# Index staging for the indirect DMAs, the queue and schedule of the dense layer-norm stores, and the order of the edge inputs

A Trainium2 kernel in raw Bass, reviewed for correctness before it was run.

## The reference

~~~python
import numpy as np
import jax
import jax.numpy as jnp
def _softmax(x, axis=-1):
    return jax.nn.softmax(x, axis=axis)
def _gelu(x):
    return jax.nn.gelu(x, approximate=True)
def _silu(x):
    return jax.nn.silu(x)
def _sigmoid(x):
    return jax.nn.sigmoid(x)
def _layernorm(x, axis=-1, eps=1e-05):
    m = jnp.mean(x, axis=axis, keepdims=True)
    v = jnp.var(x, axis=axis, keepdims=True)
    return (x - m) / jnp.sqrt(v + eps)
def _scatter_add(tgt, idx, src, axis=0):
    return tgt.at[idx].add(src)
def _segment_sum(src, seg, n):
    return jax.ops.segment_sum(src, seg, n)
kernel_name = 'mk_gnn_resnorm_d1_gnn_r32_07c37c'
def setup_inputs(seed: int=0):
    np.random.seed(seed)
    _w = jnp.asarray
    def _rec_inputs():
        import jax
        import jax.numpy as jnp
        _gk = jax.random.key(seed)
        x = -0.000202 + 1 * jax.random.normal(jax.random.fold_in(_gk, 1), (50000, 128), jnp.float32)
        src = jax.random.randint(jax.random.fold_in(_gk, 2), (25000,), 0, 50000, jnp.int32)
        dst = jnp.minimum((50000 * jax.random.uniform(jax.random.fold_in(_gk, 3), (25000,)) ** 2.0).astype(jnp.int32), 49999)
        _o = jnp.argsort(dst, stable=True)
        src = src[_o]
        dst = dst[_o]
        return (x, src, dst)
    x, src, dst = _rec_inputs()
    def _L0_gnn_setup():
        import jax, jax.numpy as jnp
        import numpy as np
        N, E, D, H = (50000, 25000, 128, 4)
        DH = D // H
        BN_EPS = 1e-05
        key = jax.random.key(seed)
        ks = jax.random.split(key, 16)
        s = 0.02
        inp = {'x': jax.random.normal(ks[0], (N, D), dtype=jnp.float32), 'edge_index': jax.random.randint(ks[1], (2, E), 0, N, dtype=jnp.int64), 'Wk': jax.random.normal(ks[2], (D, D), dtype=jnp.float32) * s, 'bk': jnp.zeros((D,), jnp.float32), 'Wm': jax.random.normal(ks[3], (D, D), dtype=jnp.float32) * s, 'bm': jnp.zeros((D,), jnp.float32), 'Wq': jax.random.normal(ks[4], (D, D), dtype=jnp.float32) * s, 'bq': jnp.zeros((D,), jnp.float32), 'W1': jax.random.normal(ks[5], (D, D), dtype=jnp.float32) * s, 'b1': jnp.zeros((D,), jnp.float32), 'gamma': jnp.ones((D,), jnp.float32), 'beta': jnp.zeros((D,), jnp.float32), 'W2': jax.random.normal(ks[6], (D, D), dtype=jnp.float32) * s, 'b2': jnp.zeros((D,), jnp.float32)}
        return inp
    _L0_gnn_all = _L0_gnn_setup()
    _L0_gnn_in = {k: v for k, v in _L0_gnn_all.items() if k in ('Wk', 'bk', 'Wm', 'bm', 'Wq', 'bq', 'W1', 'b1', 'gamma', 'beta', 'W2', 'b2')}
    del _L0_gnn_all
    return {'x': x, 'src': src, 'dst': dst, 'L0_gnn_Wk': _L0_gnn_in['Wk'], 'L0_gnn_bk': _L0_gnn_in['bk'], 'L0_gnn_Wm': _L0_gnn_in['Wm'], 'L0_gnn_bm': _L0_gnn_in['bm'], 'L0_gnn_Wq': _L0_gnn_in['Wq'], 'L0_gnn_bq': _L0_gnn_in['bq'], 'L0_gnn_W1': _L0_gnn_in['W1'], 'L0_gnn_b1': _L0_gnn_in['b1'], 'L0_gnn_gamma': _L0_gnn_in['gamma'], 'L0_gnn_beta': _L0_gnn_in['beta'], 'L0_gnn_W2': _L0_gnn_in['W2'], 'L0_gnn_b2': _L0_gnn_in['b2']}
def reference(x, src, dst, L0_gnn_Wk, L0_gnn_bk, L0_gnn_Wm, L0_gnn_bm, L0_gnn_Wq, L0_gnn_bq, L0_gnn_W1, L0_gnn_b1, L0_gnn_gamma, L0_gnn_beta, L0_gnn_W2, L0_gnn_b2):
    import jax
    import jax.numpy as jnp
    def _L0_gnn_ref(x, edge_index, Wk, bk, Wm, bm, Wq, bq, W1, b1, gamma, beta, W2, b2):
        import jax, jax.numpy as jnp
        import numpy as np
        N, E, D, H = (50000, 25000, 128, 4)
        DH = D // H
        BN_EPS = 1e-05
        src = edge_index[0]
        dst = edge_index[1]
        x_i = x[dst]
        x_j = x[src]
        key = (x_i @ Wk + bk).reshape(-1, H, DH)
        msg = (x_j @ Wm + bm).reshape(-1, H, DH)
        query = (x_j @ Wq + bq).reshape(-1, H, DH) / jnp.sqrt(jnp.float32(DH))
        scores = jnp.sum(query * key, axis=2)
        smax = jax.ops.segment_max(scores, src, num_segments=N)
        e = jnp.exp(scores - smax[src])
        ssum = jax.ops.segment_sum(e, src, num_segments=N)
        alpha = e / ssum[src]
        cnt = jax.ops.segment_sum(jnp.ones((scores.shape[0],), jnp.float32), src, num_segments=N)
        alpha = alpha * cnt[src][:, None]
        out_e = (msg * alpha[:, :, None]).reshape(-1, D)
        out = jax.ops.segment_sum(out_e, dst, num_segments=N)
        h = out @ W1 + b1
        mean = jnp.mean(h, axis=0)
        var = jnp.var(h, axis=0)
        h = (h - mean) * jax.lax.rsqrt(var + BN_EPS) * gamma + beta
        h = jax.nn.relu(h)
        return h @ W2 + b2
    edge_index = jnp.stack([src, dst])
    x = _layernorm(x + _L0_gnn_ref(x, edge_index, L0_gnn_Wk, L0_gnn_bk, L0_gnn_Wm, L0_gnn_bm, L0_gnn_Wq, L0_gnn_bq, L0_gnn_W1, L0_gnn_b1, L0_gnn_gamma, L0_gnn_beta, L0_gnn_W2, L0_gnn_b2), axis=-1)
    return x
_drawn_inputs = setup_inputs
def setup_inputs(seed=0):
    import zlib
    import numpy as np
    out = dict(_drawn_inputs(seed))
    spreads = {'L0_gnn_bk': (0.0, 0.8),
     'L0_gnn_bm': (0.0, 0.1),
     'L0_gnn_bq': (0.0, 0.8),
     'L0_gnn_b1': (0.0, 0.8),
     'L0_gnn_gamma': (1.0, 0.547),
     'L0_gnn_beta': (0.0, 0.503),
     'L0_gnn_b2': (0.0, 0.1)}
    factors = {'L0_gnn_Wk': 8.0, 'L0_gnn_Wq': 8.0}
    for name, (base, spread) in spreads.items():
        noise = np.random.default_rng([zlib.crc32(name.encode()), seed]).standard_normal(out[name].shape)
        drawn = base * np.exp(spread * noise) if base else spread * noise
        out[name] = jnp.asarray(drawn.astype(out[name].dtype))
    for name, factor in factors.items():
        out[name] = (out[name] * factor).astype(out[name].dtype)
    return out
~~~

## The kernel before

This version passed the check below.

Parts that the change does not touch are left out, as marked.

~~~python
import math
from contextlib import ExitStack
import concourse.bass as bass
from concourse import mybir
F32 = mybir.dt.float32
BF16 = mybir.dt.bfloat16
I32 = mybir.dt.int32
U16 = mybir.dt.uint16
ALU = mybir.AluOpType
ACT = mybir.ActivationFunctionType
AX = mybir.AxisListType
N = 50000
E = 25000
D = 128
H = 4
DH = D // H
EPS = 1e-5
P = 128
TILES = -(-E // P)
U = 7
GROUPS = TILES // U
PAIRS = GROUPS // 2
QUADS = GROUPS // 4
GW = U * P
ROWS = TILES * P
SORT = 256
SR = TILES // 2
LP = E // SORT
NPP = 390
CN = 13
CHUNKS = NPP // CN
RINGD = 6
CW = CN * D
CA = 9
TAIL = N - P * NPP
LOW = -1.0e30
SKIP = 100000
HALF = N // 2
def build(nc, x, src, dst, Wk, bk, Wm, bm, Wq, bq, W1, b1, gamma, beta, W2, b2, y, DEBUG=None):
    ctx = ExitStack()
    with ctx:
        def sb(name, shape, dt=F32):
            return ctx.enter_context(nc.sbuf_tensor(name, shape, dt))
        def sem(name):
            return ctx.enter_context(nc.semaphore(name))
        xdst_d = nc.dram_tensor("xdst_d", [GROUPS, P, GW], F32).ap()
        scores_d = nc.dram_tensor("scores_d", [ROWS, H], F32).ap()
        alpha_d = nc.dram_tensor("alpha_d", [ROWS, H], F32).ap()
        back_d = nc.dram_tensor("back_d", [P * SORT], I32).ap()
        same_d = nc.dram_tensor("same_d", [P * SORT], BF16).ap()
        ident = sb("ident", [P, P])
        down = sb("down", [P, P])
        up = sb("up", [P, P])
        heads = sb("heads", [P, H])
        wk, wq, wm, w1, w2 = (sb(n, [P, D]) for n in ("wk", "wq", "wm", "w1", "w2"))
        bkc, bqc, b1c, gammac, betac = (sb(n, [P, 1]) for n in ("bkc", "bqc", "b1c", "gammac", "betac"))
        bmr = sb("bmr", [P, D])
        b2r = sb("b2r", [P, D])
        epsc = sb("epsc", [P, 1])
        sign_i = sb("sign_i", [P, 2], I32)
        signs = sb("signs", [P, 6])
        turn = sb("turn", [P, 5, SORT])
        place = sb("place", [P, SORT])
        big = sb("big", [P, ROWS])
        dst_i = sb("dst_i", [P, TILES], I32)
        src_i = sb("src_i", [P, TILES], I32)
        out_i = sb("out_i", [P, TILES], I32)
        row_i = sb("row_i", [P, TILES], I32)
        back_i = sb("back_i", [P, TILES], I32)
        stage = sb("stage", [P, 2, U], I32)
        rows = sb("rows", [P, 2, GW])
        ringA = sb("ringA", [P, 2, GW])
        ringB = sb("ringB", [P, 2, GW])
        zring = sb("zring", [P, 4, GW])
        flags = sb("flags", [P, 4, GW + 2], BF16)
        small = sb("small", [P, 2, U * H])
        sc = sb("sc", [P, TILES * H])
        gs = sb("gs", [P, H, TILES])
        sums = sb("sums", [P, 2, GROUPS])
        bn = sb("bn", [P, 12])
        rest = sb("rest", [P, D])
        lnst = sb("lnst", [P, RINGD, CN * 6])
        lnsm = sb("lnsm", [P, RINGD, 8, CN])
        room = sb("room", [P, RINGD * CW])
        used = [0]
        def take(n):
            used[0] += n
            assert used[0] <= RINGD * CW
            return room[:, used[0] - n:used[0]]
        va, vb, t1, t2 = (take(SORT) for _ in range(4))
# ... lines 91 to 93 left out
        later = take(SORT)
        seqno = take(SORT).bitcast(I32)
        way = take(SORT).bitcast(I32)
        same16 = take(SORT // 2).bitcast(BF16)
        raw = take(2 * SORT).bitcast(I32)
        one_i = take(2).bitcast(I32)
        seg = take((H + 1) * SORT)
        fwd = take((H + 1) * SORT)
# ... lines 102 to 106 left out
        carry = take(8)
        xin = [room[:, i * CW:(i + 1) * CW] for i in range(RINGD)]
        PS = [ctx.enter_context(nc.psum_tensor(f"ps{i}", [P, 1024], F32)) for i in range(4)]
        pace = {n: sem(f"pace_{n}") for n in ("sp", "pool", "act", "dve", "pe")}
# ... lines 111 to 121 left out
        marks_out = sem("marks_out")
        kd_in = [sem(f"kd_in{h}") for h in range(2)]
        kd_saved = [sem(f"kd_saved{h}") for h in range(2)]
        kd_turned = sem("kd_turned")
        kx_ready = sem("kx_ready")
        k_made = sem("k_made")
        k_kept = sem("k_kept")
        qs_in = [sem(f"qs_in{h}") for h in range(2)]
        qs_turned = sem("qs_turned")
        qx_ready = sem("qx_ready")
        q_made = sem("q_made")
# ... lines 133 to 171 left out
        def hold(eng, name, s, value):
            if isinstance(value, int):
                if value > 0:
                    eng.wait_ge(s, value)
            else:
                eng.wait_ge(s, value)
                eng.sem_inc(pace[name], 1)
        class Steps:
            def __init__(self, eng, name, s):
                self.eng, self.name, self.sem, self.n, self.local = eng, name, s, 0, 0
            def __call__(self, ins):
                ins.then_inc(self.sem, 1)
                self.local += 1
            def skip(self, n):
                self.settle()
                self.eng.sem_inc(self.sem, n)
                self.local += n
            def until(self, local):
                hold(self.eng, self.name, self.sem, self.n + local)
            def settle(self):
                hold(self.eng, self.name, self.sem, self.n + self.local)
            def loop(self, eng, first, last, body):
                self.n, self.local = self.n + self.local, 0
                start = self.n
                body(first)
                self.settle()
                once = self.local
                self.local = 0
                with eng.Fori(first + 1, last) as i:
                    self.n = start + once + (i - (first + 1)) * once
                    body(i)
                    self.settle()
                    assert self.local == once, (self.local, once)
                self.n, self.local = start + (last - first) * once, 0
        def group(t, g):
            return t[:, bass.ds(g * GW, GW)]
        block = ctx.enter_context(nc.Block())
        @block.sync
        def _(sp):
            sp.wait_ge(raw_clear, 1)
            for a, edges_ in ((0, dst), (SORT, src)):
                sp.dma_start(raw[0:LP, a:a + SORT],
                             edges_[0:LP * SORT].rearrange("(p n) -> p n", p=LP)).then_inc(lists_in, 16)
# ... lines 215 to 223 left out
            sp.dma_start(same_d.rearrange("(p n) -> p n", p=P), same16).then_inc(marks_out, 16)
            def save(i):
                for h in range(2):
                    hold(sp, "sp", kd_in[h], (i + 1) * 16 * U)
                    sp.dma_start(xdst_d[bass.ds(2 * i + h, 1), :, :].rearrange("o p n -> (o p) n"),
                                 rows[:, h, :]).then_inc(kd_saved[h], 16)
            save(0)
            with sp.Fori(1, PAIRS) as i:
                save(i)
            sp.wait_ge(way_ready, 1)
            sp.dma_start(back_d.rearrange("(p n) -> p n", p=P), way).then_inc(back_out, 16)
            sp.wait_ge(back_out, 16)
            sp.dma_start(back_i[:, :], back_d[0:ROWS].rearrange("(p t) -> p t", p=P)).then_inc(back_in, 16)
            sp.wait_ge(s_kept, GROUPS)
            sp.dma_start(scores_d.rearrange("(p t) h -> p (t h)", p=P), sc[:, :]).then_inc(scores_out, 16)
            sp.wait_ge(weights_ready, 1)
            sp.dma_start(alpha_d.rearrange("(p f) h -> p (f h)", p=SR), bwd[0:SR, 0:H * SORT]).then_inc(alpha_out, 16)
            sp.wait_ge(marks_out, 16)
            def load_marks(i):
                for h in range(4):
                    g = 4 * i + h
                    hold(sp, "sp", h_kept, g - 3)
                    sp.dma_start(flags[:, h, 0:GW + 1],
                                 same_d[bass.ds(g * GW, GW + 1)].partition_broadcast(P)).then_inc(f_in[h], 16)
            load_marks(0)
            with sp.Fori(1, QUADS) as i:
                load_marks(i)
            xv = x[0:P * NPP, :].rearrange("(p n) d -> p (n d)", p=P)
            sp.wait_ge(alpha_out, 16)
            def dense(i):
                for k in range(RINGD):
                    hold(sp, "sp", d_out[k], i * 16)
                    sp.dma_start(xin[k], xv[:, bass.ds((RINGD * i + k) * CW, CW)]).then_inc(d_in[k], 16)
            dense(0)
            with sp.Fori(1, CHUNKS // RINGD) as i:
                dense(i)
            sp.wait_ge(d_out[0], 16 * (CHUNKS // RINGD))
            sp.dma_start(xin[0][0:TAIL, 0:D], x[P * NPP:N, :]).then_inc(tail_in, 16)
            def load_rows(i):
                for h in range(4):
                    g = 4 * i + h
                    hold(sp, "sp", e_done, g - 3)
                    sp.dma_start(zring[:, h, :],
                                 xdst_d[bass.ds(g, 1), :, :].rearrange("o p n -> (o p) n")).then_inc(e_in[h], 16)
            load_rows(0)
            with sp.Fori(1, QUADS) as i:
                load_rows(i)
            for k in range(RINGD):
                sp.wait_ge(d_out[k], 16 * (CHUNKS // RINGD))
            sp.wait_ge(tail_out, 16)
            for h in range(2):
                sp.wait_ge(e_out[h], 16 * U * PAIRS)
        @block.gpsimd
        def _(pool):
            step = Steps(pool, "pool", pool_step)
            step(pool.memset(ident[:, :], 0.0))
            step(pool.memset(down[:, :], 0.0))
            step(pool.memset(up[:, :], 0.0))
            step(pool.memset(heads[:, :], 0.0))
            step(pool.memset(turn[:, :, :], 1.0))
            step(pool.memset(signs[:, :], 1.0))
            step(pool.memset(epsc[:, :], EPS))
            step(pool.iota(sign_i[:, 0:1], [[0, 1]], base=0, channel_multiplier=1))
            step(pool.iota(seqno, [[1, SORT]], base=0, channel_multiplier=SORT))
            step(pool.iota(place[:, :].bitcast(I32), [[1, 2], [TILES, P]], base=0, channel_multiplier=2))
            step.settle()
            for m, base in ((ident, 0), (down, 1), (up, -1)):
                step(pool.affine_select(out=m[:, :], in_=m[:, :], compare_op=ALU.not_equal, fill=1.0, base=base,
                                        pattern=[[-1, P]], channel_multiplier=1))
            step.settle()
            for h in range(H):
                step(pool.memset(heads[DH * h:DH * h + DH, h:h + 1], 1.0 / math.sqrt(DH)))
                step.settle()
            for k in range(4):
                w = 2 ** k
                v = turn[:, k, :].rearrange("p (n q) -> p n q", q=4 * w)
                step(pool.memset(v[:, :, w:3 * w], -1.0))
            step(pool.memset(turn[:, 4, :].rearrange("p (n q) -> p n q", q=32)[:, :, 16:32], -1.0))
            step.settle()
            for q in range(4):
                b13, b14 = q & 1, q >> 1
                for col, s in ((1, b13), (2, b14), (3, b13 ^ b14)):
                    if s:
                        step(pool.memset(signs[32 * q:32 * q + 32, col:col + 1], -1.0))
                        step.settle()
            pool.sem_inc(consts, 1)
            def ahead(index, i, h):
                g = 2 * i + h
                step(pool.tensor_copy(stage[:, h, :], index[:, bass.ds(g * U, U)]))
                step.settle()
            def gather(i, h, table, index, out, width, done):
                ahead(index, i, h)
                for k in range(U):
                    pool.indirect_dma_start(
                        out=out[:, h, k * width:(k + 1) * width], out_offset=None, in_=table,
                        in_offset=bass.IndirectOffsetOnAxis(ap=stage[:, h, k:k + 1], axis=0)).then_inc(done[h], 16)
            pool.wait_ge(indexed, 1)
            def keys(i):
                for h in range(2):
                    hold(pool, "pool", kd_turned, 2 * i + h - 1)
                    hold(pool, "pool", kd_saved[h], i * 16)
                    gather(i, h, x[:, :], dst_i, rows, D, kd_in)
            step.loop(pool, 0, PAIRS, keys)
            pool.wait_ge(kd_turned, GROUPS)
            for h in range(2):
                pool.wait_ge(kd_saved[h], 16 * PAIRS)
            def scores(i):
                for h in range(2):
                    hold(pool, "pool", qs_turned, 2 * i + h - 1)
                    gather(i, h, x[:, :], src_i, rows, D, qs_in)
            step.loop(pool, 0, PAIRS, scores)
            pool.wait_ge(qs_turned, GROUPS)
            pool.wait_ge(indexed, 2)
            pool.wait_ge(scores_out, 16)
            def by_src(i):
                for h in range(2):
                    hold(pool, "pool", g_kept, 2 * i + h - 1)
                    gather(i, h, scores_d[:, :], row_i, small, H, g_in)
            step.loop(pool, 0, PAIRS, by_src)
            pool.wait_ge(g_kept, GROUPS)
            pool.wait_ge(back_in, 16)
            pool.wait_ge(alpha_out, 16)
            def by_dst(i):
                for h in range(2):
                    hold(pool, "pool", o_made, 2 * i + h - 1)
                    gather(i, h, alpha_d[:, :], back_i, small, H, a_in)
            step.loop(pool, 0, PAIRS, by_dst)
            pool.wait_ge(rest_ready, 1)
            def add(i):
                for k in range(RINGD):
                    hold(pool, "pool", d_in[k], (i + 1) * 16)
                    v = xin[k].rearrange("p (n d) -> p n d", d=D)
                    pool.tensor_tensor(v, v, rest[:, :].unsqueeze(1).to_broadcast([P, CN, D]),
                                       ALU.add).then_inc(d_added, 1)
            add(0)
            with pool.Fori(1, CHUNKS // RINGD) as i:
                add(i)
            pool.wait_ge(tail_in, 16)
            pool.tensor_tensor(xin[0][0:TAIL, 0:D], xin[0][0:TAIL, 0:D], rest[0:TAIL, :], ALU.add).then_inc(d_added, 1)
            for k in range(RINGD):
                pool.wait_ge(d_out[k], 16 * (CHUNKS // RINGD))
            pool.wait_ge(tail_out, 16)
            def finals(i):
                for h in range(2):
                    hold(pool, "pool", e_out[h], i * 16 * U)
                    ahead(out_i, i, h)
                    hold(pool, "pool", e_done, 2 * i + h + 1)
                    for k in range(U):
                        pool.indirect_dma_start(
                            out=y[:, :], out_offset=bass.IndirectOffsetOnAxis(ap=stage[:, h, k:k + 1], axis=0),
                            in_=rows[:, h, k * D:(k + 1) * D], in_offset=None,
                            bounds_check=N - 1, oob_is_err=False).then_inc(e_out[h], 16)
            step.loop(pool, 0, PAIRS, finals)
        @block.scalar
        def _(act):
            step = Steps(act, "act", act_step)
            act.wait_ge(biases_in, 16 * 7)
            def keys(i):
                for h in range(2):
                    g = 2 * i + h
                    hold(act, "act", kd_turned, g + 1)
                    hold(act, "act", k_made, g - 1)
                    act.activation(ringA[:, h, :], PS[0][:, 0:GW], ACT.Identity).then_inc(kx_ready, 1)
                    hold(act, "act", k_made, g + 1)
                    act.activation(group(big, g), PS[1][:, 0:GW], ACT.Identity, bias=bkc[:, 0:1]).then_inc(k_kept, 1)
            keys(0)
            with act.Fori(1, PAIRS) as i:
                keys(i)
            act.wait_ge(k_made, GROUPS)
            def scores(i):
                for h in range(2):
                    g = 2 * i + h
                    hold(act, "act", qs_turned, g + 1)
                    hold(act, "act", m_made, g - 1)
                    act.activation(ringA[:, h, :], PS[0][:, 0:GW], ACT.Identity).then_inc(qx_ready, 1)
            scores(0)
            with act.Fori(1, PAIRS) as i:
                scores(i)
            act.wait_ge(soft_act, 1)
            act.activation(seg[0:SR, 0:H * SORT], bwd[0:SR, 0:H * SORT], ACT.Exp).then_inc(soft_exp, 1)
            def square(i):
                for h in range(2):
                    g = 2 * i + h
                    hold(act, "act", h_kept, g + 1)
                    step.settle()
                    step(act.activation(rows[:, h, :], group(big, g), ACT.Square,
                                        accum_out=sums[:, 1, bass.ds(g, 1)]))
                    act.sem_inc(pace["act"], 1)
            step.loop(act, 0, PAIRS, square)
            step.settle()
            act.sem_inc(squares, 1)
            act.wait_ge(bn_var, 1)
            act.activation(bn[:, 3:4], bn[:, 2:3], ACT.Sqrt, bias=epsc[:, 0:1]).then_inc(bn_sd, 1)
            act.wait_ge(bn_bias, 1)
            act.activation(bn[:, 8:9], bn[:, 7:8], ACT.Relu).then_inc(bn_rest, 1)
            def normalise(n, k, p, data, out, done):
                for j in range(n):
                    ins = act.activation(out[0:p, j * D:(j + 1) * D], data[0:p, j * D:(j + 1) * D], ACT.Identity,
                                         bias=lnsm[0:p, k, 6, j:j + 1], scale=lnsm[0:p, k, 5, j:j + 1])
                ins.then_inc(done, 1)
            def root(n, k, p, sd):
                act.activation(lnsm[0:p, k, 4, 0:n], lnsm[0:p, k, 3, 0:n], ACT.Sqrt, scale=1.0 / D,
                               bias=epsc[0:p, 0:1]).then_inc(sd, 1)
            yv = y[0:P * NPP, :].rearrange("(p n) d -> p (n d)", p=P)
            def store(c, k):
                hold(act, "act", d_var, c + 1)
                root(CN, k, P, d_sd)
                hold(act, "act", d_scale, c + 1)
                normalise(CA, k, P, xin[k], xin[k], d_done)
                hold(act, "act", d_done, c + 1)
                hold(act, "act", d_part, c + 1)
                act.dma_start(yv[:, bass.ds(c * CW, CW)], xin[k]).then_inc(d_out[k], 16)
            def dense(i):
                for k in range(RINGD):
                    store(RINGD * i + k, k)
            dense(0)
            with act.Fori(1, CHUNKS // RINGD) as i:
                dense(i)
            act.wait_ge(d_var, CHUNKS + 1)
            root(1, 0, TAIL, d_sd)
            act.wait_ge(d_scale, CHUNKS + 1)
            normalise(1, 0, TAIL, xin[0], xin[0], d_done)
            act.wait_ge(d_done, CHUNKS + 1)
            act.dma_start(y[P * NPP:N, :], xin[0][0:TAIL, 0:D]).then_inc(tail_out, 16)
            def relu(g, h):
                hold(act, "act", e_made, g - 1)
                act.activation(ringA[:, h, :], group(big, g), ACT.Relu, bias=bn[:, 7:8],
                               scale=bn[:, 5:6]).then_inc(e_relu, 1)
            def edge_root(g, h):
                hold(act, "act", e_var, g + 1)
                root(U, h, P, e_sd)
            def final(g, h, scattered):
                hold(act, "act", e_scale, g + 1)
                hold(act, "act", e_out[h % 2], scattered * 16 * U)
                normalise(U, h, P, zring[:, h, :], rows[:, h % 2, :], e_done)
            def edges(i):
                for h in range(4):
                    g = 4 * i + h
                    relu(g, h % 2)
                    if not isinstance(g, int) or g > 0:
                        edge_root(g - 1, (h - 1) % 4)
                    if not isinstance(g, int) or g > 1:
                        final(g - 2, (h - 2) % 4, 2 * i + h // 2 - 1)
            edges(0)
            with act.Fori(1, QUADS) as i:
                edges(i)
            edge_root(GROUPS - 1, 3)
            final(GROUPS - 2, 2, PAIRS - 1)
            final(GROUPS - 1, 3, PAIRS - 1)
        @block.vector
        def _(dve):
# ... lines 475 to 477 left out
            def exchange(a, b, w):
                ia, ib = two(a, w), two(b, w)
                step.settle()
                step(dve.tensor_tensor(ib[:, :, 0, :], ia[:, :, 0, :], ia[:, :, 1, :], ALU.min))
                step(dve.tensor_tensor(ib[:, :, 1, :], ia[:, :, 0, :], ia[:, :, 1, :], ALU.max))
                return b, a
            def mirror(a, b, w):
                ia, ib = two(a, w), two(b, w)
                step.settle()
                step(dve.tensor_tensor(ib[:, :, 0, :], ia[:, :, 0, :], ia[:, :, 1, ::-1], ALU.min))
                step(dve.tensor_tensor(ib[:, :, 1, :], ia[:, :, 0, ::-1], ia[:, :, 1, :], ALU.max))
                return b, a
            def sign(a, b, col):
                step.settle()
                step(dve.tensor_scalar(b, a, signs[:, col:col + 1], None, ALU.mult))
                return b, a
            def sort(a, b):
# ... lines 495 to 499 left out
                for k in range(9, 16):
# ... lines 501 to 503 left out
                    if k < 14:
                        step.settle()
                        step(dve.tensor_tensor(b, a, turn[:, k - 9, :], ALU.mult))
                        a, b = b, a
                    if k == 13:
# ... lines 509 to 544 left out
            def unpack(v):
# ... lines 546 to 548 left out
                step(dve.tensor_scalar(t2, hi, -2.0, float(2 * HALF + 32895 - HALF + 128 - HALF), ALU.mult, ALU.add))
                step(dve.tensor_scalar(key, hi, float(HALF - 128), None, ALU.add))
                step.settle()
                step(dve.tensor_tensor(t1, t1, t2, ALU.mult))
                step.settle()
                step(dve.tensor_tensor(key, key, t1, ALU.add))
                step.settle()
                step(dve.tensor_scalar(key1, key, 1.0, None, ALU.add))
                step.settle()
            def mark(same, n):
# ... lines 559 to 564 left out
                dve.wait_ge(shifted, 2 * n + 2)
                rows_ = P if n == 0 else SR
                step(dve.tensor_copy(same[0:rows_, SORT:SORT + 1], PS[0][0:rows_, 2:3]))
                step.settle()
# ... lines 569 to 571 left out
            dve.wait_ge(consts, 1)
            step(dve.tensor_scalar(sign_i[:, 1:2], sign_i[:, 0:1], 1, None, ALU.bitwise_and))
            step.settle()
            step(dve.tensor_scalar(signs[:, 0:1], sign_i[:, 1:2], -2.0, 1.0, ALU.mult, ALU.add))
            dve.wait_ge(lists_in, 64)
            step(dve.tensor_copy(key, raw[:, 0:SORT]))
            step(dve.tensor_scalar(key1, raw[:, 0:SORT], 1.0, None, ALU.add))
            step(dve.tensor_copy(pay, raw[:, SORT:2 * SORT]))
            step.settle()
# ... lines 581 to 591 left out
            falls = dve.value_load(one_i[0:1, 0:1], min_val=0, max_val=E)
            before = step.local
            with dve.If(falls > 0):
                lo, hi = va.bitcast(U16)[:, 0::2], va.bitcast(U16)[:, 1::2]
                high(key, t1, t2, hi)
                step(dve.tensor_copy(lo, pay))
                v = sort(va, vb)
                unpack(v)
            with dve.Else():
                dve.sem_inc(dve_step, step.local - before)
            mark(same1, 0)
            step(dve.tensor_copy(same16, same1[:, 0:SORT]))
            step(dve.scalar_tensor_tensor(t2, same1[:, 1:SORT + 1], float(SKIP), key, ALU.mult, ALU.add))
            step.settle()
            dve.sem_inc(marks, 1)
            dve.wait_ge(turned, 1)
            for m, (dest, top) in enumerate(((dst_i, N - 1.0), (src_i, N - 1.0), (out_i, 2.0 * SKIP))):
                psv = PS[m][:, 0:2 * P].rearrange("p (c t) -> p c t", c=2)[:, :, 0:SR]
                step(dve.tensor_scalar(dest[:, :].rearrange("p (t c) -> p c t", c=2), psv, top, None, ALU.min))
            step.settle()
            dve.sem_inc(indexed, 1)
            step(dve.tensor_copy(t1, place[:, :].bitcast(I32)))
            step.settle()
            step(dve.tensor_copy(key, pay))
            step(dve.tensor_scalar(t2[:, 0:1], sign_i[:, 0:1], float(SR), None, ALU.is_ge))
            step.settle()
            step(dve.tensor_scalar(t2[:, 0:1], t2[:, 0:1], float(ROWS), None, ALU.mult))
            step.settle()
            v0 = va if v is vb else vb
            other = v
            lo, hi = v0.bitcast(U16)[:, 0::2], v0.bitcast(U16)[:, 1::2]
            step(dve.tensor_scalar(lo, t1, t2[:, 0:1], None, ALU.add))
            step.settle()
            high(key, t1, t2, hi)
            v = sort(v0, other)
            unpack(v)
            step(dve.tensor_copy(later, pay))
            free = va if v is vb else vb
            lo, hi = free.bitcast(U16)[:, 0::2], free.bitcast(U16)[:, 1::2]
            step(dve.tensor_copy(lo, seqno))
            high(later, t1, t2, hi)
            w = sort(free, v)
            step(dve.tensor_copy(way, w.bitcast(U16)[:, 0::2]))
            step.settle()
            dve.sem_inc(way_ready, 1)
            mark(same2, 1)
            dve.sem_inc(marks, 1)
            dve.wait_ge(turned, 2)
            psv = PS[0][:, 0:2 * P].rearrange("p (c t) -> p c t", c=2)[:, :, 0:SR]
            step(dve.tensor_scalar(row_i[:, :].rearrange("p (t c) -> p c t", c=2), psv, ROWS - 1.0, None, ALU.min))
            step.settle()
            dve.sem_inc(indexed, 1)
            def scores(i):
                for h in range(2):
                    g = 2 * i + h
                    hold(dve, "dve", q_made, g + 1)
                    hold(dve, "dve", s_made, g - 1)
                    dve.scalar_tensor_tensor(ringB[:, h, :], PS[1][:, 0:GW], bqc[:, 0:1], group(big, g),
                                             ALU.add, ALU.mult).then_inc(qk_ready, 1)
                    hold(dve, "dve", m_made, g + 1)
                    hold(dve, "dve", qk_ready, g + 1)
                    dve.tensor_tensor(group(big, g).rearrange("p (n d) -> p n d", d=D),
                                      PS[2][:, 0:GW].rearrange("p (n d) -> p n d", d=D),
                                      bmr[:, :].unsqueeze(1).to_broadcast([P, U, D]), ALU.add).then_inc(m_kept, 1)
                    hold(dve, "dve", s_made, g + 1)
                    dve.tensor_copy(sc[:, bass.ds(g * U * H, U * H)], PS[3][:, 0:U * H]).then_inc(s_kept, 1)
            dve.wait_ge(k_kept, GROUPS)
            dve.wait_ge(biases_in, 16 * 7)
            scores(0)
            with dve.Fori(1, PAIRS) as i:
                scores(i)
            sp_, sn_ = same2[0:SR, 0:SORT], same2[0:SR, 1:SORT + 1]
            K = H + 1
# ... lines 665 to 670 left out
            def cross(a, b, back, last, whole, start, op0, op1):
# ... lines 672 to 674 left out
                step(dve.tensor_copy(pack[0:SR, H:H + n], whole.to_broadcast([SR, n])))
                step(dve.memset(cscan[0:n, SR:SR + 1] if back else cscan[0:n, 0:1], start))
                step.settle()
                dve.sem_inc(soft_pe, 1)
# ... lines 679 to 684 left out
                if back:
                    step(dve.tensor_tensor_scan(cscan[0:n, 0:SR][:, ::-1], m[:, ::-1], v[:, ::-1], start, op0, op1))
                else:
                    step(dve.tensor_tensor_scan(cscan[0:n, 1:SR + 1], m, v, start, op0, op1))
                step.settle()
# ... lines 690 to 694 left out
            def forward(a, b, mask, start, op0, op1, whole):
                step.settle()
                for j in range(a, b):
                    step(dve.tensor_tensor_scan(fwdv[:, j, :], mask, segv[:, j, :], start, op0, op1))
                cross(a, b, False, fwdv[:, a:b, SORT - 1:SORT], whole, start, op0, op1)
                for j in range(a, b):
                    step(dve.tensor_tensor_scan(fwdv[:, j, :], mask, segv[:, j, :], carry[0:SR, j - a:j - a + 1],
# ... lines 702 to 723 left out
            def take_scores(i):
                for h in range(2):
                    g = 2 * i + h
                    hold(dve, "dve", g_in[h], (i + 1) * 16 * U)
                    dve.tensor_copy(gs[:, :, bass.ds(g * U, U)],
                                    small[:, h, :].rearrange("p (t h) -> p h t", h=H)).then_inc(g_kept, 1)
            take_scores(0)
            with dve.Fori(1, PAIRS) as i:
# ... lines 732 to 751 left out
            def weigh(g, h, i):
                hold(dve, "dve", a_in[h], i * 16 * U)
                hold(dve, "dve", o_turned, g - 1)
                dve.tensor_tensor(ringA[:, h, :].rearrange("p (n d) -> p n d", d=DH),
                                  group(big, g).rearrange("p (n d) -> p n d", d=DH),
                                  small[:, h, :].unsqueeze(2).to_broadcast([P, U * H, DH]),
                                  ALU.mult).then_inc(o_made, 1)
            def scan(g, h, i):
                hold(dve, "dve", o_turned, g + 1)
# ... lines 761 to 768 left out
            def keep(g, h):
                hold(dve, "dve", h_made, g + 1)
                dve.scalar_tensor_tensor(group(big, g), flags[:, h, 1:GW + 1], 0.0, PS[2 * (h % 2) + 1][:, 0:GW],
                                         ALU.is_equal, ALU.mult,
                                         accum_out=sums[:, 0, bass.ds(g, 1)]).then_inc(h_kept, 1)
            def run_group(i):
                for h in range(4):
# ... lines 776 to 834 left out
            def finish(c, k, base):
# ... lines 836 to 841 left out
                for j in range(CA, CN):
# ... lines 843 to 845 left out
                    if j < CN - 1:
                        step(ins)
                ins.then_inc(d_part, 1)
            OWN = CN + 4 + 1 + CN - CA - 1
            def chunk(c, k):
# ... lines 851 to 893 left out
            finish(CHUNKS - 1, k, step.local)
            dve.wait_ge(d_added, CHUNKS + 1)
            dve.wait_ge(d_done, CHUNKS)
            moments(1, 0, TAIL, xin[0], d_var)
            dve.wait_ge(d_sd, CHUNKS + 1)
            factors(1, 0, TAIL, d_scale)
            dve.wait_ge(d_done, CHUNKS + 1)
            def edges(i):
                for h in range(4):
# ... lines 903 to 921 left out
        def _(pe):
# ... lines 923 to 950 left out
            pe.wait_ge(weights_in, 16 * 5)
            def keys(i):
                for h in range(2):
                    g = 2 * i + h
                    hold(pe, "pe", kd_in[h], (i + 1) * 16 * U)
                    hold(pe, "pe", kx_ready, g)
                    flip(PS[0], rows[:, h, :]).then_inc(kd_turned, 1)
                    hold(pe, "pe", kx_ready, g + 1)
                    hold(pe, "pe", k_kept, g)
# ... lines 960 to 964 left out
            pe.wait_ge(indexed, 2)
            def scores(i):
                for h in range(2):
                    g = 2 * i + h
                    hold(pe, "pe", qs_in[h], (i + 1) * 16 * U)
                    hold(pe, "pe", qx_ready, g)
                    flip(PS[0], rows[:, h, :]).then_inc(qs_turned, 1)
                    hold(pe, "pe", qx_ready, g + 1)
                    hold(pe, "pe", qk_ready, g)
# ... lines 974 to 989 left out
            def cross(n, back):
# ... lines 991 to 995 left out
                pe.wait_ge(soft_pe, asked[0])
                at = 1 if back else 0
                pe.transpose(PS[3][0:SR, 512:512 + n], cscan[0:n, at:at + SR],
                             ident[0:n, 0:n]).then_inc(soft_dve, 1)
            pe.wait_ge(s_kept, GROUPS)
            cross(1, False)
            cross(1, True)
            pe.wait_ge(g_kept, GROUPS)
            for h in range(H):
                for c in range(2):
                    last = pe.transpose(PS[0][0:SR, (2 * h + c) * P:(2 * h + c + 1) * P],
                                        gs[:, h, :].rearrange("p (t c) -> p c t", c=2)[:, c, :], ident[:, :])
            last.then_inc(soft_dve, 1)
            for back in (False, True, False, True):
                cross(H, back)
            def flip_sums(g, h):
                hold(pe, "pe", o_made, g + 1)
                hold(pe, "pe", run_sums, g - 1)
                flip(PS[2 * h], ringA[:, h, :]).then_inc(o_turned, 1)
# ... lines 1015 to 1020 left out
            first_layer(0, 0)
            with pe.Fori(1, PAIRS) as i:
                for h in range(2):
                    g = 2 * i + h
# ... lines 1025 to 1039 left out
            edges(0)
            with pe.Fori(1, PAIRS) as i:
                edges(i)
_NAMES = ["x", "src", "dst", "L0_gnn_Wk", "L0_gnn_bk", "L0_gnn_Wm", "L0_gnn_bm", "L0_gnn_Wq", "L0_gnn_bq",
          "L0_gnn_W1", "L0_gnn_b1", "L0_gnn_gamma", "L0_gnn_beta", "L0_gnn_W2", "L0_gnn_b2"]
def kernel(**inputs):
    import numpy as np
    import concourse.bacc as bacc
    from concourse.bass_utils import run_bass_kernel_spmd as run
    nc = bacc.Bacc("TRN2", target_bir_lowering=False, num_devices=1)
    arrays, args = {}, []
    for name in _NAMES:
        a = np.ascontiguousarray(np.asarray(inputs[name])[::-1] if name in ('src','dst') else inputs[name])
        arrays[f"in_{name}"] = a
        args.append(nc.dram_tensor(f"in_{name}", a.shape, mybir.dt.from_np(a.dtype), kind="ExternalInput").ap())
    y = nc.dram_tensor("y", (N, D), F32, kind="ExternalOutput").ap()
    build(nc, *args, y)
    return run(nc, [arrays], core_ids=[0]).results[0]["y"]
~~~

## The change

The change takes waits off two critical paths. GpSimd copies the next group's indices into a four-slot `stage` ring while the current group's indirect DMAs are issued, with seven pad columns on every index tensor so that the last prefetch stays in bounds. In the dense pass the stores of `y` move from the ScalarE queue to the SP queue, four chunks behind the loads, and ScalarE takes the square root of chunk c before it normalises chunk c-1. The host no longer reverses `src` and `dst`, so the edges arrive in the order drawn.

~~~diff
--- before.py
+++ after.py
@@ -30,8 +30,9 @@
 CN = 13
 CHUNKS = NPP // CN
 RINGD = 6
 CW = CN * D
+LAG = 4
 CA = 9
 TAIL = N - P * NPP
 LOW = -1.0e30
 SKIP = 100000
@@ -61,14 +62,14 @@
         signs = sb("signs", [P, 6])
         turn = sb("turn", [P, 5, SORT])
         place = sb("place", [P, SORT])
         big = sb("big", [P, ROWS])
-        dst_i = sb("dst_i", [P, TILES], I32)
-        src_i = sb("src_i", [P, TILES], I32)
-        out_i = sb("out_i", [P, TILES], I32)
-        row_i = sb("row_i", [P, TILES], I32)
-        back_i = sb("back_i", [P, TILES], I32)
-        stage = sb("stage", [P, 2, U], I32)
+        dst_i = sb("dst_i", [P, TILES + U], I32)
+        src_i = sb("src_i", [P, TILES + U], I32)
+        out_i = sb("out_i", [P, TILES + U], I32)
+        row_i = sb("row_i", [P, TILES + U], I32)
+        back_i = sb("back_i", [P, TILES + U], I32)
+        stage = sb("stage", [P, 4, U], I32)
         rows = sb("rows", [P, 2, GW])
         ringA = sb("ringA", [P, 2, GW])
         ringB = sb("ringB", [P, 2, GW])
         zring = sb("zring", [P, 4, GW])
@@ -232,9 +233,9 @@
                 save(i)
             sp.wait_ge(way_ready, 1)
             sp.dma_start(back_d.rearrange("(p n) -> p n", p=P), way).then_inc(back_out, 16)
             sp.wait_ge(back_out, 16)
-            sp.dma_start(back_i[:, :], back_d[0:ROWS].rearrange("(p t) -> p t", p=P)).then_inc(back_in, 16)
+            sp.dma_start(back_i[:, 0:TILES], back_d[0:ROWS].rearrange("(p t) -> p t", p=P)).then_inc(back_in, 16)
             sp.wait_ge(s_kept, GROUPS)
             sp.dma_start(scores_d.rearrange("(p t) h -> p (t h)", p=P), sc[:, :]).then_inc(scores_out, 16)
             sp.wait_ge(weights_ready, 1)
             sp.dma_start(alpha_d.rearrange("(p f) h -> p (f h)", p=SR), bwd[0:SR, 0:H * SORT]).then_inc(alpha_out, 16)
@@ -249,17 +250,30 @@
             with sp.Fori(1, QUADS) as i:
                 load_marks(i)
             xv = x[0:P * NPP, :].rearrange("(p n) d -> p (n d)", p=P)
             sp.wait_ge(alpha_out, 16)
+            yv = y[0:P * NPP, :].rearrange("(p n) d -> p (n d)", p=P)
+            def store(c, k):
+                hold(sp, "sp", d_done, c + 1)
+                hold(sp, "sp", d_part, c + 1)
+                sp.dma_start(yv[:, bass.ds(c * CW, CW)], xin[k]).then_inc(d_out[k], 16)
             def dense(i):
                 for k in range(RINGD):
+                    c = RINGD * i + k
+                    if not isinstance(c, int) or c >= LAG:
+                        store(c - LAG, (k - LAG) % RINGD)
                     hold(sp, "sp", d_out[k], i * 16)
-                    sp.dma_start(xin[k], xv[:, bass.ds((RINGD * i + k) * CW, CW)]).then_inc(d_in[k], 16)
+                    sp.dma_start(xin[k], xv[:, bass.ds(c * CW, CW)]).then_inc(d_in[k], 16)
             dense(0)
             with sp.Fori(1, CHUNKS // RINGD) as i:
                 dense(i)
-            sp.wait_ge(d_out[0], 16 * (CHUNKS // RINGD))
-            sp.dma_start(xin[0][0:TAIL, 0:D], x[P * NPP:N, :]).then_inc(tail_in, 16)
+            for c in range(CHUNKS - LAG, CHUNKS):
+                store(c, c % RINGD)
+                if c == CHUNKS - LAG:
+                    sp.wait_ge(d_out[0], 16 * (CHUNKS // RINGD))
+                    sp.dma_start(xin[0][0:TAIL, 0:D], x[P * NPP:N, :]).then_inc(tail_in, 16)
+            sp.wait_ge(d_done, CHUNKS + 1)
+            sp.dma_start(y[P * NPP:N, :], xin[0][0:TAIL, 0:D]).then_inc(tail_out, 16)
             def load_rows(i):
                 for h in range(4):
                     g = 4 * i + h
                     hold(sp, "sp", e_done, g - 3)
@@ -283,8 +297,10 @@
             step(pool.memset(turn[:, :, :], 1.0))
             step(pool.memset(signs[:, :], 1.0))
             step(pool.memset(epsc[:, :], EPS))
             step(pool.iota(sign_i[:, 0:1], [[0, 1]], base=0, channel_multiplier=1))
+            for index in (dst_i, src_i, out_i, row_i, back_i):
+                step(pool.memset(index[:, TILES:TILES + U], 0))
             step(pool.iota(seqno, [[1, SORT]], base=0, channel_multiplier=SORT))
             step(pool.iota(place[:, :].bitcast(I32), [[1, 2], [TILES, P]], base=0, channel_multiplier=2))
             step.settle()
             for m, base in ((ident, 0), (down, 1), (up, -1)):
@@ -306,49 +322,41 @@
                     if s:
                         step(pool.memset(signs[32 * q:32 * q + 32, col:col + 1], -1.0))
                         step.settle()
             pool.sem_inc(consts, 1)
-            def ahead(index, i, h):
-                g = 2 * i + h
-                step(pool.tensor_copy(stage[:, h, :], index[:, bass.ds(g * U, U)]))
-                step.settle()
-            def gather(i, h, table, index, out, width, done):
-                ahead(index, i, h)
-                for k in range(U):
-                    pool.indirect_dma_start(
-                        out=out[:, h, k * width:(k + 1) * width], out_offset=None, in_=table,
-                        in_offset=bass.IndirectOffsetOnAxis(ap=stage[:, h, k:k + 1], axis=0)).then_inc(done[h], 16)
+            def stream(index, free, issue):
+                step(pool.tensor_copy(stage[:, 0, :], index[:, 0:U]))
+                def groups(i):
+                    for h in range(4):
+                        g = 4 * i + h
+                        free(g, h % 2, 2 * i + h // 2)
+                        step(pool.tensor_copy(stage[:, (h + 1) % 4, :], index[:, bass.ds((g + 1) * U, U)]))
+                        step.until(step.local - 1)
+                        issue(g, h % 2, lambda k: bass.IndirectOffsetOnAxis(ap=stage[:, h, k:k + 1], axis=0))
+                step.loop(pool, 0, QUADS, groups)
+            def gather(table, index, out, width, done, free):
+                def issue(g, r, at):
+                    for k in range(U):
+                        pool.indirect_dma_start(out=out[:, r, k * width:(k + 1) * width], out_offset=None, in_=table,
+                                                in_offset=at(k)).then_inc(done[r], 16)
+                stream(index, free, issue)
+            def rows_saved(g, r, turn):
+                hold(pool, "pool", kd_turned, g - 1)
+                hold(pool, "pool", kd_saved[r], turn * 16)
             pool.wait_ge(indexed, 1)
-            def keys(i):
-                for h in range(2):
-                    hold(pool, "pool", kd_turned, 2 * i + h - 1)
-                    hold(pool, "pool", kd_saved[h], i * 16)
-                    gather(i, h, x[:, :], dst_i, rows, D, kd_in)
-            step.loop(pool, 0, PAIRS, keys)
+            gather(x[:, :], dst_i, rows, D, kd_in, rows_saved)
             pool.wait_ge(kd_turned, GROUPS)
             for h in range(2):
                 pool.wait_ge(kd_saved[h], 16 * PAIRS)
-            def scores(i):
-                for h in range(2):
-                    hold(pool, "pool", qs_turned, 2 * i + h - 1)
-                    gather(i, h, x[:, :], src_i, rows, D, qs_in)
-            step.loop(pool, 0, PAIRS, scores)
+            gather(x[:, :], src_i, rows, D, qs_in, lambda g, r, turn: hold(pool, "pool", qs_turned, g - 1))
             pool.wait_ge(qs_turned, GROUPS)
             pool.wait_ge(indexed, 2)
             pool.wait_ge(scores_out, 16)
-            def by_src(i):
-                for h in range(2):
-                    hold(pool, "pool", g_kept, 2 * i + h - 1)
-                    gather(i, h, scores_d[:, :], row_i, small, H, g_in)
-            step.loop(pool, 0, PAIRS, by_src)
+            gather(scores_d[:, :], row_i, small, H, g_in, lambda g, r, turn: hold(pool, "pool", g_kept, g - 1))
             pool.wait_ge(g_kept, GROUPS)
             pool.wait_ge(back_in, 16)
             pool.wait_ge(alpha_out, 16)
-            def by_dst(i):
-                for h in range(2):
-                    hold(pool, "pool", o_made, 2 * i + h - 1)
-                    gather(i, h, alpha_d[:, :], back_i, small, H, a_in)
-            step.loop(pool, 0, PAIRS, by_dst)
+            gather(alpha_d[:, :], back_i, small, H, a_in, lambda g, r, turn: hold(pool, "pool", o_made, g - 1))
             pool.wait_ge(rest_ready, 1)
             def add(i):
                 for k in range(RINGD):
                     hold(pool, "pool", d_in[k], (i + 1) * 16)
@@ -362,19 +370,14 @@
             pool.tensor_tensor(xin[0][0:TAIL, 0:D], xin[0][0:TAIL, 0:D], rest[0:TAIL, :], ALU.add).then_inc(d_added, 1)
             for k in range(RINGD):
                 pool.wait_ge(d_out[k], 16 * (CHUNKS // RINGD))
             pool.wait_ge(tail_out, 16)
-            def finals(i):
-                for h in range(2):
-                    hold(pool, "pool", e_out[h], i * 16 * U)
-                    ahead(out_i, i, h)
-                    hold(pool, "pool", e_done, 2 * i + h + 1)
-                    for k in range(U):
-                        pool.indirect_dma_start(
-                            out=y[:, :], out_offset=bass.IndirectOffsetOnAxis(ap=stage[:, h, k:k + 1], axis=0),
-                            in_=rows[:, h, k * D:(k + 1) * D], in_offset=None,
-                            bounds_check=N - 1, oob_is_err=False).then_inc(e_out[h], 16)
-            step.loop(pool, 0, PAIRS, finals)
+            def scatter(g, r, at):
+                hold(pool, "pool", e_done, g + 1)
+                for k in range(U):
+                    pool.indirect_dma_start(out=y[:, :], out_offset=at(k), in_=rows[:, r, k * D:(k + 1) * D],
+                                            in_offset=None, bounds_check=N - 1, oob_is_err=False).then_inc(e_out[r], 16)
+            stream(out_i, lambda g, r, turn: hold(pool, "pool", e_out[r], turn * 16 * U), scatter)
         @block.scalar
         def _(act):
             step = Steps(act, "act", act_step)
             act.wait_ge(biases_in, 16 * 7)
@@ -423,29 +426,28 @@
                 ins.then_inc(done, 1)
             def root(n, k, p, sd):
                 act.activation(lnsm[0:p, k, 4, 0:n], lnsm[0:p, k, 3, 0:n], ACT.Sqrt, scale=1.0 / D,
                                bias=epsc[0:p, 0:1]).then_inc(sd, 1)
-            yv = y[0:P * NPP, :].rearrange("(p n) d -> p (n d)", p=P)
-            def store(c, k):
+            def chunk_root(c, k):
                 hold(act, "act", d_var, c + 1)
                 root(CN, k, P, d_sd)
+            def chunk_rows(c, k):
                 hold(act, "act", d_scale, c + 1)
                 normalise(CA, k, P, xin[k], xin[k], d_done)
-                hold(act, "act", d_done, c + 1)
-                hold(act, "act", d_part, c + 1)
-                act.dma_start(yv[:, bass.ds(c * CW, CW)], xin[k]).then_inc(d_out[k], 16)
             def dense(i):
                 for k in range(RINGD):
-                    store(RINGD * i + k, k)
+                    c = RINGD * i + k
+                    chunk_root(c, k)
+                    if not isinstance(c, int) or c > 0:
+                        chunk_rows(c - 1, (k - 1) % RINGD)
             dense(0)
             with act.Fori(1, CHUNKS // RINGD) as i:
                 dense(i)
+            chunk_rows(CHUNKS - 1, RINGD - 1)
             act.wait_ge(d_var, CHUNKS + 1)
             root(1, 0, TAIL, d_sd)
             act.wait_ge(d_scale, CHUNKS + 1)
             normalise(1, 0, TAIL, xin[0], xin[0], d_done)
-            act.wait_ge(d_done, CHUNKS + 1)
-            act.dma_start(y[P * NPP:N, :], xin[0][0:TAIL, 0:D]).then_inc(tail_out, 16)
             def relu(g, h):
                 hold(act, "act", e_made, g - 1)
                 act.activation(ringA[:, h, :], group(big, g), ACT.Relu, bias=bn[:, 7:8],
                                scale=bn[:, 5:6]).then_inc(e_relu, 1)
@@ -606,9 +608,9 @@
             dve.sem_inc(marks, 1)
             dve.wait_ge(turned, 1)
             for m, (dest, top) in enumerate(((dst_i, N - 1.0), (src_i, N - 1.0), (out_i, 2.0 * SKIP))):
                 psv = PS[m][:, 0:2 * P].rearrange("p (c t) -> p c t", c=2)[:, :, 0:SR]
-                step(dve.tensor_scalar(dest[:, :].rearrange("p (t c) -> p c t", c=2), psv, top, None, ALU.min))
+                step(dve.tensor_scalar(dest[:, 0:TILES].rearrange("p (t c) -> p c t", c=2), psv, top, None, ALU.min))
             step.settle()
             dve.sem_inc(indexed, 1)
             step(dve.tensor_copy(t1, place[:, :].bitcast(I32)))
             step.settle()
@@ -637,9 +639,9 @@
             mark(same2, 1)
             dve.sem_inc(marks, 1)
             dve.wait_ge(turned, 2)
             psv = PS[0][:, 0:2 * P].rearrange("p (c t) -> p c t", c=2)[:, :, 0:SR]
-            step(dve.tensor_scalar(row_i[:, :].rearrange("p (t c) -> p c t", c=2), psv, ROWS - 1.0, None, ALU.min))
+            step(dve.tensor_scalar(row_i[:, 0:TILES].rearrange("p (t c) -> p c t", c=2), psv, ROWS - 1.0, None, ALU.min))
             step.settle()
             dve.sem_inc(indexed, 1)
             def scores(i):
                 for h in range(2):
@@ -1048,9 +1050,9 @@
     from concourse.bass_utils import run_bass_kernel_spmd as run
     nc = bacc.Bacc("TRN2", target_bir_lowering=False, num_devices=1)
     arrays, args = {}, []
     for name in _NAMES:
-        a = np.ascontiguousarray(np.asarray(inputs[name])[::-1] if name in ('src','dst') else inputs[name])
+        a = np.ascontiguousarray(inputs[name])
         arrays[f"in_{name}"] = a
         args.append(nc.dram_tensor(f"in_{name}", a.shape, mybir.dt.from_np(a.dtype), kind="ExternalInput").ap())
     y = nc.dram_tensor("y", (N, D), F32, kind="ExternalOutput").ap()
     build(nc, *args, y)
~~~

## The check

The check is the build for the chip, then a run in the instruction-level simulator with its race detector on. The run must end, and the outputs must be finite and agree with the reference within bounds. The ways it can end:

A. it passes
B. a data race: two accesses to the same memory (SBUF, PSUM or DRAM) that nothing orders, a PSUM bank conflict among them
C. a semaphore race: a wait that different increments can meet, or an increment or clear that is not ordered with a wait and can change what the wait sees
D. deadlock or hang: instructions wait on each other for ever, whether the build finds the cycle, the simulator stops, or the run times out
E. NaN or inf turns up in an output or on the way
F. wrong values: finite, but they differ from the reference by more than the check allows
G. a read of memory that was never written or still holds another tile's data, or an access out of bounds
H. the build refuses the kernel: no space, an operand or instruction that the hardware rules do not allow, or a check of the builder such as low-precision accumulation
I. the chip stops the program with an error

## The review, before the run

Numbers used: TILES 196, U 7, GROUPS 28, QUADS 7, CHUNKS 30, RINGD 6, LAG 4, TAIL 80.

**Stage ring, read after write.** `stream` copies group 0 before `step.loop`, which folds that increment into `self.n`. In a trip the copy for g+1 makes `local` h+1, and `step.until(step.local - 1)` waits for n+h, which is the copy for g. Each trip makes four steps, so the assertion on `once` holds. One later increment may be in flight, but it comes from the same in-order engine, as with `d_added`.

**Stage ring, write after read.** At g the copy overwrites slot (g+1)%4, last used by group g-3.
- The gathers wait for a consumer count of g-1, so groups up to g-2 have landed and been consumed.
- The scatter waits on `e_out[g%2]`, which has the other parity. The `free` call at g-1 already waited for (g-1)//2 groups of parity (g+1)%2, which includes g-3.
- Between streams, slot 0 holds the settled pad copy. Group 24 is covered by the full waits, or by `o_made` ≥ 26 after the alpha stream.

**Bounds and padding.** The last prefetch reads columns 196 to 202 of 203. GpSimd memsets them in all five tensors and settles before use. The pad is staged but never issued. Producers now write `0:TILES`, so shapes still match.

**`rows` and `small`.** `turn` is 2i + h//2 = g//2, the number of earlier uses of that half. The `kd_saved` and `e_out` thresholds therefore equal the old ones.

**Dense ring on SP.** Before loading chunk c, SP stores c-4 from slot (k-4)%6; for k=0 that is slot 2, which is correct. Chunk c-6 was stored at step c-2, so `hold(sp, "sp", d_out[k], i * 16)` waits on a store already issued. Each store waits for `d_done` and `d_part`, covering the ScalarE columns below CA and the VectorE columns above.

**Deadlock.** `store(0)` blocks SP with chunks 0 to 3 loaded. `d_done` for chunk 0 needs `chunk_root(1)`, hence `d_var` ≥ 2 and chunks 1 and 2, which are loaded. VectorE seems to finish c-1 inside chunk c, so `d_part` for chunk 0 needs only chunk 1. ScalarE's new order adds one chunk of lookahead. A cycle would need VectorE to await `d_done` of chunk c-1 before `d_var` of chunk c. That body is hidden, but a six-slot ring gives no reason for such a wait.

**Tail.** Stores reach chunk 25 inside `dense`, so `d_out[0]` reaches 80 from chunks 0, 6, 12, 18 and 24. SP then loads the tail into `xin[0]`. ScalarE finishes chunk 29 before it waits for `d_var` 31, so VectorE's `d_done` ≥ 30 is met. SP stores the tail after `d_done` 31, and GpSimd waits for every `d_out` and `tail_out` before scattering. `load_rows` starts later than before, but nothing in the tail needs it.

**`lnsm` reuse.** ScalarE's reads for c reach VectorE's writes for c+6 through `d_done`, the store, `d_out`, the load, `d_in` and `d_added`.

**Space.** The visible tensors total about 210.5 KB per partition, 196 bytes more than before. The Trainium skill's SBUF page gives about 208 KiB (212,992 bytes) usable.

**Edge order.** This deserves the least trust. The drawn `dst` is sorted, so `falls` should be 0 and the `Else` branch now runs: `dve.sem_inc(dve_step, step.local - before)`. It restores the step count. `key`, `key1` and `pay` already come from `raw`. The next sort writes both halves of `v0` before reading them, so skipping the first sort leaves nothing unwritten. Some of the sort and the padding value are not shown, but the branch is plainly built for this input.

Chances: A 83, B 4, C 2, D 4, E 1, F 3, G 1, H 2, I 0.

Forecast: A

## The result

The version passed the check.

## Which parts matter

Each of these was run through the same check:

- the change without its part at lines 236 to 261 (from `sp.dma_start(back_i[:, :], back_d[0:ROWS].rearrange("(p t) -> p t", p=`) of the kernel before: was refused by the build ("AssertionError: in_.size() = 25088, out.size() = 25984 in_.shape = (128, 196), out.shape = (128, 203) /   line 1045, in kernel: build(nc, *args, y) /   line 210, in build: @block.sync")
- the change without its part at lines 427 to 447 (from `yv = y[0:P * NPP, :].rearrange("(p n) d -> p (n d)", p=P)`) of the kernel before: failed with a data race ("RaceCondition: Single-core race (core 0) / WRITE(y) without proper synchronization with prior op WRITE(y) that updates d_out0 to 16, but this WRITE only waited on d_out0 >= 0. Both are SDMA packets (numbered per (queue, engine) ring, over the whole run, in the order their producers registered them): prior is packets on HWDGE queue of SP (qSPDynamicHW) engines 0,1,2,3,4,5,6,7,8,9,10,11,12,13,14,15 (#81 on engine 0); current is packets on HWDGE queue of Activation (qActDynamicHW) engines 0,1,2,3,4,5,6,7,8,9,10,11,12,13,14,15 (#0 on engine 0): different DMA")

## Why

**One store per chunk.** The store of `yv[:, bass.ds(c * CW, CW)]` is now issued by SP alone, and ScalarE's copy is gone. A run decides this point: with ScalarE's old part kept, the race detector reported that a WRITE of `y` on the Activation queue "only waited on d_out0 >= 0" and so was not ordered with a prior one on the SP queue. The new SP store waits for `d_done` and `d_part` at c + 1, which cover the columns ScalarE and VectorE normalise.

**The lag.** SP stores chunk c-4, then runs `hold(sp, "sp", d_out[k], i * 16)`, then loads chunk c. That hold needs chunk c-6, whose store was issued two steps earlier.
- A lag of 7 would put the store of chunk c-6 one step after the hold that needs it (not run).
- A lag of 1 would also hang (not run). SP would stand at `store(0, 0)`, ahead of its load of chunk 1, waiting for `d_done` 1. ScalarE would stand at `chunk_root(0, 0)`, ahead of `chunk_rows(0, 0)`, waiting for `d_var` 1, and `d_var` 1 needs chunk 1.
- With a lag of 4, chunks 0 to 3 are loaded before the first store.

**The tail.** VectorE runs `dve.wait_ge(d_done, CHUNKS)` before the tail's `moments`, which gives `d_var` 31. ScalarE runs `chunk_rows(CHUNKS - 1, RINGD - 1)`, which gives `d_done` 30, before `act.wait_ge(d_var, CHUNKS + 1)`. With those two ScalarE lines swapped, each engine would wait for the other (not run). Slot 0 is free for the tail after chunks 0, 6, 12, 18 and 24. Their stores are all issued inside `dense`, so `d_out[0]` can reach 80. GpSimd still waits for every `d_out` and for `tail_out` before it scatters to `y`.

**The stage ring.** The first copy is counted into `self.n` when `step.loop` starts. At position h the prefetch raises `local` to h + 1, and `step.until(step.local - 1)` waits for n + h, the copy for the group about to be issued. The prefetch overwrites slot (g+1)%4, last used by group g-3. The gathers have waited until group g-2 was consumed. The scatter's `free` at g-1 waited for the `e_out` parity that contains g-3. Keeping two slots would have put the prefetch on the indices of group g-1, whose DMAs may be in flight (not run).

**The padding.** The last prefetch reads columns 196 to 202 of 203, which GpSimd memsets and settles first. Whole-tensor accesses had to shrink to `0:TILES`. A run shows it for one of them: without the SP part the build stopped at 25088 against 25984 elements, that is 196 against 203 columns. Because the build stopped there, that run says nothing about SP's new stores.

**The edge order.** The drawn `dst` is sorted, so the first sort should not be needed. The `Else` branch adds `step.local - before` to `dve_step`, so later `settle` waits keep their targets. Without that increment they would never be met (not run). The next sort writes both 16-bit halves of `v0` before using it.

**Not settled.** No run isolates the ring depth, the lag, the pad memsets or ScalarE's reordering. The computation of `falls` is not printed, so the branch taken is inferred from the sorted input. VectorE's chunk body is only partly printed, so its place in the dense pipeline is known mainly from the run having ended.

## On a chip

The pass shows correct order and values in the simulator, but no time is shown, so whether the prefetch and the moved stores are faster on a chip is open. The Trainium skill's page "ScalarE: Activation LUTs" says results such as `Sqrt` come from table splines and are not exact in fp32; the change leaves that function as it was.

## The review in hindsight

The forecast was right. The deciding steps were the counts: the ring's reuse distance under both kinds of `free` wait, the store of chunk c-6 issued before SP waits for it, and `d_done` 30 coming before ScalarE waits for `d_var` 31.

Two arguments were thinner than the rest. On a possible deadlock it said "a six-slot ring gives no reason for such a wait", which is plausibility rather than a line of code, although the body in question is not printed. It also checked what SP's stores wait for without saying that ScalarE's store had to vanish in the same change. The diff shows both halves, and the run without ScalarE's part races on `y` for exactly that reason.

## What to carry to other kernels

When a DMA store moves to another engine's queue, check that the old issuer is gone and that the new one waits for every producer; here, leaving both in place raced on the output. When a tensor is padded for a prefetch, find every access that took the whole tensor, because the element counts may no longer match; here the build refused one such DMA.
